# A change to a kernel

A Trainium2 kernel in Tile for eight cores. Each change is traced through the code before it is run; then its result is given, and at the end why.

## The inputs

From the reference program:

~~~python
kernel_name = 'mk_macaron_d1_jaxref_r8_e11100'
~~~

The reference program's inputs, by name, type and shape, before any split over the cores:

~~~text
L0_attn_x: bfloat16 [8, 256, 256]
L0_attn_Wq: bfloat16 [256, 2048]
L0_attn_bq: bfloat16 [2048]
L0_attn_Wk: bfloat16 [256, 2048]
L0_attn_bk: bfloat16 [2048]
L0_attn_Wv: bfloat16 [256, 2048]
L0_attn_bv: bfloat16 [2048]
L0_attn_Wo: bfloat16 [2048, 256]
L0_attn_bo: bfloat16 [256]
L0_ffn_router: bfloat16 [256, 8]
L0_ffn_w_up_gate: bfloat16 [8, 256, 352]
L0_ffn_w_down: bfloat16 [8, 176, 256]
L0_ffn_shared_w_up_gate: bfloat16 [256, 1408]
L0_ffn_shared_w_down: bfloat16 [704, 256]
~~~

## The kernel

This version passes the check below.

~~~python
import concourse.bass as bass
import concourse.tile as tile
from concourse import mybir
BF = mybir.dt.bfloat16
HF = mybir.dt.float16
F32 = mybir.dt.float32
ALU = mybir.AluOpType
AF = mybir.ActivationFunctionType
AX = mybir.AxisListType
NH = 16
SCALE = 1.0 / (128.0 ** 0.5)
CAP = 640.0
GROUP = [list(range(8))]
N_CORES = 8
def input_shard_spec():
    return {"L0_attn_x": (("core_a", "core_b", "hbm"), None, None)}
def kernel(tc: tile.TileContext, ins: dict, outs: list) -> None:
    nc = tc.nc
    V, S, G, T = nc.vector, nc.scalar, nc.gpsimd, nc.tensor
    out = outs[0]
    ET = mybir.EngineType
    def after(ins_, dep):
        tc.add_manual_dep(ins_.ins, dep.ins.name, mybir.DependencyInfo(mybir.DependencyClass.Sync, mybir.DependencyReason.DATA), reason="issue order")
    with (
        tc.tile_pool(name="const", bufs=1) as cp,
        tc.tile_pool(name="wts", bufs=1) as wp,
        tc.tile_pool(name="act", bufs=1) as ap_,
        tc.tile_pool(name="rot", bufs=3) as rp,
        tc.tile_pool(name="small", bufs=2) as sp,
        tc.tile_pool(name="pmm", bufs=5, space=bass.MemoryType.PSUM) as pmm,
        tc.tile_pool(name="pacc", bufs=1, space=bass.MemoryType.PSUM) as pacc,
        tc.tile_pool(name="ptr", bufs=2, space=bass.MemoryType.PSUM) as ptr,
        tc.manual_schedule(engines={ET.PE, ET.DVE, ET.Activation, ET.Pool, ET.SP}),
    ):
        xb = ap_.tile([128, 2, 256], BF, name="xb")
        nc.sync.dma_start(out=xb[:], in_=ins["L0_attn_x"][0].rearrange("(a p) d -> p a d", p=128))
        rt = wp.tile([128, 2, 8], BF, name="rt")
        nc.scalar.dma_start(out=rt[:], in_=ins["L0_ffn_router"].rearrange("(k p) e -> p k e", p=128))
        sgu = wp.tile([128, 2, 1408], BF, name="sgu")
        nc.sync.dma_start(out=sgu[:], in_=ins["L0_ffn_shared_w_up_gate"].rearrange("(k p) f -> p k f", p=128))
        mgu = [wp.tile([128, 8, 352], BF, name=f"mgu{k}") for k in range(2)]
        for k in range(2):
            nc.sync.dma_start(
                out=mgu[k][:], in_=ins["L0_ffn_w_up_gate"][:, k * 128 : (k + 1) * 128, :].rearrange("e p f -> p e f")
            )
        swdh = wp.tile([128, 256], BF, name="swdh")
        nc.scalar.dma_start(out=swdh[64:128, :], in_=ins["L0_ffn_shared_w_down"][640:704])
        S.preload_act_table(AF.Silu)
        swd = wp.tile([128, 5, 256], BF, name="swd")
        nc.sync.dma_start(out=swd[:], in_=ins["L0_ffn_shared_w_down"][0:640].rearrange("(k p) d -> p k d", p=128))
        mwd = wp.tile([128, 11, 256], BF, name="mwd")
        nc.sync.dma_start(out=mwd[:], in_=ins["L0_ffn_w_down"].rearrange("e i d -> (e i) d").rearrange("(p k) d -> p k d", k=11))
        mg = wp.tile([128, 2, 2, 1408], BF, name="mg")
        sh = wp.tile([128, 2, 2, 64], BF, name="sh")
        warm = cp.tile([128, 512], BF, name="warm")
        V.memset(warm[:], 0.0)
        onesm = cp.tile([128, 128], BF, name="onesm")
        G.memset(onesm[:], 1.0)
        ident = cp.tile([128, 128], HF, name="ident")
        G.affine_select(out=ident[:], in_=onesm[:], pattern=[[-1, 128]], compare_op=ALU.is_equal, fill=0.0, base=0, channel_multiplier=1)
        nhalf = cp.tile([128, 2], F32, name="nhalf")
        G.memset(nhalf[:], -0.5)
        upper = cp.tile([128, 128], BF, name="upper")
        G.affine_select(out=upper[:], in_=onesm[:], pattern=[[1, 128]], compare_op=ALU.is_gt, fill=0.0, base=0, channel_multiplier=-1)
        tri = cp.tile([128, 8], BF, name="tri")
        G.affine_select(out=tri[:], in_=onesm[:, 0:8], pattern=[[1, 8]], compare_op=ALU.is_gt, fill=0.0, base=0, channel_multiplier=-1)
        every_c = [cp.tile([128, 16], BF, name=f"every{i}") for i in range(2)]
        mine_c = [cp.tile([1, 16], BF, name=f"mine{i}") for i in range(2)]
        for i in range(2):
            G.memset(every_c[i][:], 0.0)
            G.memset(mine_c[i][:], 0.0)
        H = ap_.tile([128, 17, 256], HF, name="H")
        def late_consts():
            G.memset(swdh[0:64, :], 0.0)
            G.memset(H[0:64, 16, :], 0.0)
            G.tensor_copy(out=identb[:], in_=ident[:])
            G.affine_select(out=cmask[:], in_=warm[:, 0:128], pattern=[[-1, 128]], compare_op=ALU.is_ge, fill=-1.0e30, base=0, channel_multiplier=1)
        identb = cp.tile([128, 128], BF, name="identb")
        cmask = cp.tile([128, 128], BF, name="cmask")
        pid = V.partition_id()
        rmask = cp.tile([128, 128], BF, name="rmask")
        V.tensor_copy(out=rmask[:], in_=tri[:, bass.ds(pid, 1)].to_broadcast([128, 128]))
        wps = pmm.tile([128, 512], F32, name="ps")
        for _ in range(9):
            T.matmul(wps[:], lhsT=warm[:, 0:128], rhs=warm[:], start=True, stop=True)
        class Exchange:
            def __init__(self, outs, sems):
                self.outs = outs
                self.cm = tc.collective(replica_groups=GROUP, shared_outs=[o[:] for o in outs], sems=sems)
                self.cc = self.cm.__enter__()
            def send(self, i, dst, src, pat):
                inc = self.cc.remote_dma_broadcast_einops(dst, src, remote_sem=self.cc.sems[i], repeat=pat)
                return lambda: self.cc.wait_inc(self.cc.sems[i], inc, acquire=[self.outs[i][:]])
            def close(self):
                self.cm.__exit__(None, None, None)
        class LN:
            def __init__(self, x):
                self.x = x
                self.st = sp.tile([128, 2, 6], F32, name="st")
                self.mv = sp.tile([128, 2, 2], F32, name="mv")
                self.rs = sp.tile([128, 2], F32, name="rs")
                self.hi = ap_.tile([128, 2, 256], HF, name="hi")
                self.hT = ap_.tile([128, 2, 256], HF, name="hT")
            def stats(self, a):
                V.bn_stats(out=self.st[:, a, :], in_=self.x[:, a, :])
                V.bn_aggr(out=self.mv[:, a, :], in_=self.st[:, a, :])
            def rstd(self, a0, a1):
                V.tensor_scalar_add(self.rs[:, a0:a1], self.mv[:, a0:a1, 1], 1e-5)
                G.tensor_tensor(out=self.rs[:, a0:a1], in0=self.rs[:, a0:a1], in1=nhalf[:, a0:a1], op=ALU.pow)
            def norm(self, a, out):
                V.tensor_scalar(out=out, in0=self.x[:, a, :], scalar1=self.mv[:, a, 0:1], scalar2=self.rs[:, a : a + 1], op0=ALU.subtract, op1=ALU.mult)
            def hi_(self, a):
                self.norm(a, self.hi[:, a, :])
            def tr(self, a, eng, src=None, dst=None):
                src, dst = src or self.hi, dst or self.hT
                pt = ptr.tile([128, 2, 128], HF, name="pt")
                for k in range(2):
                    T.transpose(out=pt[:, k, :], in_=src[:, a, k * 128 : (k + 1) * 128], identity=ident[:])
                o = dst[:, :, a * 128 : (a + 1) * 128]
                if eng is V:
                    V.tensor_copy(out=o, in_=pt[:])
                else:
                    S.copy(out=o, in_=pt[:])
        def groups(n):
            sh_ = [("s", j) for j in range(5)] + [("h", 0)]
            mo_ = [("m", j) for j in range(11)]
            return [t[i : i + n] for t in (sh_, mo_) for i in range(0, len(t), n)]
        class FFN:
            def __init__(self, idx, ln):
                self.i, self.ln = idx, ln
                self.lo = ap_.tile([128, 2, 256], HF, name="lo")
                self.lT = ap_.tile([128, 2, 256], HF, name="lT")
                self.xf = ap_.tile([128, 2, 256], F32, name="xf")
                self.lg = sp.tile([128, 2, 8], F32, name="lg")
                self.top = sp.tile([128, 2, 8], F32, name="top")
                self.nav = sp.tile([128, 2], F32, name="nav")
                self.th = sp.tile([128, 2, 8], F32, name="th")
                self.sel = sp.tile([128, 2, 8], BF, name="sel")
                self.w = sp.tile([128, 2, 8], F32, name="w")
                self.wx = sp.tile([128, 2, 8, 16], HF, name="wx")
                self.rep = ap_.tile([128, 256], HF, name="rep")
                self.pp = {}
                self.py = None
            def lo_(self, a):
                self.ln.norm(a, self.xf[:, a, :])
                V.tensor_tensor(out=self.lo[:, a, :], in0=self.xf[:, a, :], in1=self.ln.hi[:, a, :], op=ALU.subtract)
            def lo_tr(self, a, eng):
                self.ln.tr(a, eng, self.lo, self.lT)
            def router(self, a):
                sl = slice(a * 128, (a + 1) * 128)
                pl = ptr.tile([128, 8], F32, name="pt")
                n = 0
                for src in (self.ln.hT, self.lT):
                    for k in range(2):
                        T.matmul(pl[:], lhsT=src[:, k, sl], rhs=rt[:, k, :], start=(n == 0), stop=(n == 3))
                        n += 1
                self.pl = pl
            def select(self, a):
                lg, top = self.lg[:, a, :], self.top[:, a, :]
                V.tensor_copy(out=lg, in_=self.pl[:])
                V.max(out=top, in_=lg)
                V.tensor_scalar(out=self.sel[:, a, :], in0=lg, scalar1=top[:, 1:2], scalar2=None, op0=ALU.is_ge)
            def nav_(self):
                V.tensor_tensor(out=self.nav[:], in0=self.top[:, :, 0], in1=self.top[:, :, 1], op=ALU.add)
                V.tensor_scalar_mul(self.nav[:], self.nav[:], -0.5)
            def counts(self):
                pc = ptr.tile([128, 8], F32, name="pt")
                for a in range(2):
                    T.matmul(pc[:], lhsT=onesm[:], rhs=self.sel[:, a, :], start=(a == 0), stop=(a == 1))
                return V.tensor_copy(out=mine_c[self.i][0:1, 0:8], in_=pc[0:1, :])
            def send(self, ex):
                i = self.i
                ex.send(0, every_c[i][0:8, :], mine_c[i][:], "R p f -> S (R p) f")()
                ex.close()
            def weights(self):
                for a in range(2):
                    S.activation(out=self.th[:, a, :], in_=self.lg[:, a, :], func=AF.Tanh, bias=self.nav[:, a : a + 1])
            def weights2(self):
                V.tensor_scalar(out=self.th[:], in0=self.th[:], scalar1=0.5, scalar2=0.5, op0=ALU.mult, op1=ALU.add)
                V.tensor_tensor(out=self.w[:], in0=self.th[:], in1=self.sel[:], op=ALU.mult)
            def replicate(self):
                pos = ptr.tile([128, 2, 8], F32, name="pt")
                ev = every_c[self.i][:, 0:8]
                T.matmul(pos[:, 0, :], lhsT=upper[:], rhs=self.sel[:, 0, :], start=True, stop=False)
                T.matmul(pos[:, 0, :], lhsT=rmask[:], rhs=ev, start=False, stop=True)
                T.matmul(pos[:, 1, :], lhsT=onesm[:], rhs=self.sel[:, 0, :], start=True, stop=False)
                T.matmul(pos[:, 1, :], lhsT=upper[:], rhs=self.sel[:, 1, :], start=False, stop=False)
                T.matmul(pos[:, 1, :], lhsT=rmask[:], rhs=ev, start=False, stop=True)
                for a in range(2):
                    V.scalar_tensor_tensor(
                        out=self.wx[:, a], in0=pos[:, a, :].unsqueeze(2).to_broadcast([128, 8, 16]), scalar=CAP,
                        in1=self.w[:, a, :].unsqueeze(2).to_broadcast([128, 8, 16]), op0=ALU.is_lt, op1=ALU.mult,
                    )
            def replicate2(self):
                prep = ptr.tile([128, 256], HF, name="pt")
                for a in range(2):
                    T.transpose(out=prep[:, a * 128 : (a + 1) * 128], in_=self.wx[:, a].rearrange("p e q -> p (e q)"), identity=ident[:])
                V.tensor_copy(out=self.rep[:], in_=prep[:])
            def lhs(self, kind, j, g, k):
                if kind == "s":
                    return sgu[:, k, g * 704 + j * 128 : g * 704 + (j + 1) * 128]
                if kind == "h":
                    return sh[:, k].rearrange("p g f -> p (g f)")
                return mg[:, k, g, :].rearrange("p (q k) -> p q k", k=11)[:, :, j]
            def up_mm(self, grp, sl):
                n = sl.stop - sl.start
                pg = pmm.tile([128, len(grp), n], F32, name="ps")
                pu = pmm.tile([128, len(grp), n], F32, name="ps")
                for g, p in ((0, pg), (1, pu)):
                    for i, (kind, j) in enumerate(grp):
                        if kind == "h" and g == 1:
                            continue
                        for k in range(2):
                            T.matmul(p[:, i, :], lhsT=self.lhs(kind, j, g, k), rhs=self.ln.hT[:, k, sl], start=(k == 0), stop=(k == 1))
                self.pp[grp[0], sl.start] = (pg, pu)
            def up_act(self, grp, sl):
                n = sl.stop - sl.start
                pg, pu = self.pp.pop((grp[0], sl.start))
                sg = rp.tile([128, len(grp), n], F32, name="sg")
                kind, j = grp[0]
                m = len(grp) - (grp[-1][0] == "h")
                b = j + (11 if kind == "s" else 0)
                S.activation(out=sg[:, 0:m, :], in_=pg[:, 0:m, :], func=AF.Silu)
                if m < len(grp):
                    S.activation(out=sg[64:128, m, :], in_=pg[0:64, m, :], func=AF.Silu)
                V.tensor_tensor(out=H[:, b : b + m, sl], in0=pu[:, 0:m, :], in1=sg[:, 0:m, :], op=ALU.mult)
                if m < len(grp):
                    V.tensor_tensor(out=H[64:128, 16, sl], in0=pg[64:128, m, :], in1=sg[64:128, m, :], op=ALU.mult)
            def up(self, grp, sl):
                self.up_mm(grp, sl)
                self.up_act(grp, sl)
            def scale(self, grp, sl):
                i, n = grp[0][1], len(grp)
                V.tensor_tensor(
                    out=H[:, i : i + n, sl], in0=H[:, i : i + n, sl],
                    in1=self.rep[:, sl].unsqueeze(1).to_broadcast([128, n, sl.stop - sl.start]), op=ALU.mult,
                )
            def down(self, a, ks):
                if self.py is None:
                    self.py = pacc.tile([128, 2, 256], F32, name="py")
                for i in ks:
                    rhs = mwd[:, i, :] if i < 11 else (swd[:, i - 11, :] if i < 16 else swdh[:])
                    T.matmul(self.py[:, a, :], lhsT=H[:, i, a * 128 : (a + 1) * 128], rhs=rhs, start=(i == 11), stop=(i == 10))
            def resid(self, a, xout):
                V.scalar_tensor_tensor(out=xout, in0=self.py[:, a, :], scalar=0.5, in1=self.ln.x[:, a, :], op0=ALU.mult, op1=ALU.add)
        SHK, MOK = list(range(11, 17)), list(range(11))
        G2, G4 = groups(2), groups(4)
        ALL, A0, A1 = slice(0, 256), slice(0, 128), slice(128, 256)
        ln1 = LN(xb)
        f1 = FFN(0, ln1)
        for a in range(2):
            ln1.stats(a)
            ln1.rstd(a, a + 1)
        ex1 = Exchange([every_c[0]], 1)
        late_consts()
        G.tensor_copy(out=sh[:], in_=sgu[:].rearrange("p k (g f) -> p k g f", g=2)[:, :, :, 640:704])
        for a in range(2):
            ln1.hi_(a)
        ln1.tr(0, V)
        ln1.tr(1, S)
        f1.lo_(0)
        f1.lo_(1)
        f1.up(G2[0], ALL)
        f1.lo_tr(0, V)
        f1.lo_tr(1, S)
        f1.router(0)
        f1.select(0)
        f1.router(1)
        f1.select(1)
        f1.nav_()
        f1.up_mm(G2[1], ALL)
        m1 = f1.counts()
        f1.weights()
        f1.send(ex1)
        ex2 = Exchange([every_c[1]], 1)
        f1.up_act(G2[1], ALL)
        f1.up_mm(G2[2], ALL)
        wq = wp.tile([128, 2, 2048], BF, name="wq")
        wk = wp.tile([128, 2, 2048], BF, name="wk")
        wv = wp.tile([128, 2, 2048], BF, name="wv")
        bias48 = wp.tile([48, 128], BF, name="bias48")
        d = nc.sync.dma_start(out=wv[:], in_=ins["L0_attn_Wv"].rearrange("(k p) f -> p k f", p=128))
        after(d, m1)
        for i, n in enumerate(("L0_attn_bq", "L0_attn_bk", "L0_attn_bv")):
            nc.sync.dma_start(out=bias48[i * 16 : (i + 1) * 16, :], in_=ins[n].rearrange("(h d) -> h d", h=16))
        nc.sync.dma_start(out=wq[:], in_=ins["L0_attn_Wq"].rearrange("(k p) f -> p k f", p=128))
        nc.sync.dma_start(out=wk[:], in_=ins["L0_attn_Wk"].rearrange("(k p) f -> p k f", p=128))
        wo = wp.tile([128, 16, 256], BF, name="wo")
        nc.sync.dma_start(out=wo[:], in_=ins["L0_attn_Wo"].rearrange("(h p) d -> p h d", p=128))
        bo1 = wp.tile([1, 256], BF, name="bo1")
        nc.sync.dma_start(out=bo1[:], in_=ins["L0_attn_bo"].rearrange("(o d) -> o d", o=1))
        V.tensor_copy(out=mg[:, 0].rearrange("p g (e f) -> p g e f", e=8), in_=mgu[0][:].rearrange("p e (g f) -> p g e f", g=2))
        f1.weights2()
        f1.up_act(G2[2], ALL)
        V.tensor_copy(out=mg[:, 1].rearrange("p g (e f) -> p g e f", e=8), in_=mgu[1][:].rearrange("p e (g f) -> p g e f", g=2))
        f1.up(G2[3], ALL)
        f1.up(G2[4], ALL)
        f1.up_mm(G2[5], ALL)
        f1.replicate()
        f1.up_act(G2[5], ALL)
        f1.up_mm(G2[6], ALL)
        f1.replicate2()
        f1.scale(G2[3], ALL)
        f1.scale(G2[4], ALL)
        f1.up_act(G2[6], ALL)
        f1.up_mm(G2[7], ALL)
        f1.scale(G2[5], ALL)
        f1.scale(G2[6], ALL)
        f1.up_act(G2[7], ALL)
        f1.up_mm(G2[8], ALL)
        f1.up_act(G2[8], ALL)
        f1.scale(G2[7], ALL)
        f1.scale(G2[8], ALL)
        S.preload_act_table(AF.Exp)
        f1.down(0, SHK)
        f1.down(0, MOK)
        x1 = ap_.tile([128, 2, 256], F32, name="x1")
        f1.resid(0, x1[:, 0, :])
        ln2 = LN(x1)
        ln2.stats(0)
        ln2.rstd(0, 1)
        f1.down(1, SHK)
        f1.down(1, MOK)
        pb = ptr.tile([128, 48], BF, name="pt")
        T.transpose(out=pb[:], in_=bias48[:], identity=identb[0:48, 0:48])
        bT = cp.tile([128, 32], F32, name="bT")
        bvT = cp.tile([128, 16], BF, name="bvT")
        ln2.hi_(0)
        ln2.tr(0, V)
        V.tensor_copy(out=bT[:], in_=pb[:, 0:32])
        V.tensor_scalar_mul(bT[:, 0:16], bT[:, 0:16], SCALE)
        V.tensor_copy(out=bvT[:], in_=pb[:, 32:48])
        f1.resid(1, x1[:, 1, :])
        ln2.stats(1)
        ln2.rstd(1, 2)
        ln2.hi_(1)
        hT = ln2.hT
        QT = ap_.tile([128, 256, 16], HF, name="QT")
        KT = ap_.tile([128, 16, 256], HF, name="KT")
        VV = ap_.tile([128, 2, 2048], HF, name="VV")
        OT = ap_.tile([128, 16, 256], HF, name="OT")
        def emit_v(a, c, eng):
            ps = pmm.tile([128, 512], F32, name="ps")
            for k in range(2):
                T.matmul(ps[:], lhsT=hT[:, k, a * 128 : (a + 1) * 128], rhs=wv[:, k, c * 512 : (c + 1) * 512], start=(k == 0), stop=(k == 1))
            o = VV[:, a, c * 512 : (c + 1) * 512]
            return (lambda: S.copy(out=o, in_=ps[:])) if eng is S else (lambda: V.tensor_copy(out=o, in_=ps[:]))
        def proj(w, j):
            ps = pmm.tile([128, 2, 256], F32, name="ps")
            for i in range(2):
                for k in range(2):
                    T.matmul(ps[:, i, :], lhsT=w[:, k, (j + i) * 128 : (j + i + 1) * 128], rhs=hT[:, k, :], start=(k == 0), stop=(k == 1))
            return ps
        def emit_q(j, eng):
            ps = proj(wq, j)
            if eng is S:
                for i in range(2):
                    S.activation(out=QT[:, :, j + i], in_=ps[:, i, :], func=AF.Identity, bias=bT[:, j + i : j + i + 1], scale=SCALE)
            else:
                V.scalar_tensor_tensor(
                    out=QT[:, :, j : j + 2].rearrange("p t j -> p j t"), in0=ps[:], scalar=SCALE,
                    in1=bT[:, j : j + 2].unsqueeze(2).to_broadcast([128, 2, 256]), op0=ALU.mult, op1=ALU.add,
                )
        def emit_k(j, eng):
            ps = proj(wk, j)
            def on_act():
                for i in range(2):
                    S.activation(out=KT[:, j + i, :], in_=ps[:, i, :], func=AF.Identity, bias=bT[:, 16 + j + i : 17 + j + i])
            def on_dve():
                V.tensor_tensor(out=KT[:, j : j + 2, :], in0=ps[:], in1=bT[:, 16 + j : 18 + j].unsqueeze(2).to_broadcast([128, 2, 256]), op=ALU.add)
            return on_act if eng is S else on_dve
        class Unit:
            def __init__(self, a, h0):
                self.a, self.h0 = a, h0
                self.n, self.sl = (4, 128) if a == 0 else (2, 256)
            def scores(self):
                a, n, sl = self.a, self.n, self.sl
                self.ps = ps = pmm.tile([128, n, sl], F32, name="ps")
                for i in range(n):
                    h = self.h0 + i
                    T.matmul(ps[:, i, :], lhsT=QT[:, 16 * h + 8 * a : 16 * h + 8 * a + 8, :], rhs=KT[:, h, 0:sl], start=True, stop=False)
                    T.matmul(ps[:, i, sl - 128 : sl], lhsT=ident[:], rhs=cmask[:], start=False, stop=True)
            def max_(self):
                self.nm = sp.tile([128, self.n], F32, name=f"nm{self.a}", bufs=4)
                V.tensor_reduce(out=self.nm[:], in_=self.ps[:], axis=AX.X, op=ALU.max, negate=True)
            def exp(self):
                self.P = rp.tile([128, self.n, self.sl], HF, name="P", bufs=4)
                self.ls = sp.tile([128, self.n], F32, name=f"ls{self.a}", bufs=4)
                for i in range(self.n):
                    S.activation(out=self.P[:, i, :], in_=self.ps[:, i, :], func=AF.Exp, bias=self.nm[:, i : i + 1], accum_out=self.ls[:, i : i + 1])
            def norm(self):
                rl = sp.tile([128, self.n], F32, name=f"rl{self.a}", bufs=4)
                V.reciprocal(out=rl[:], in_=self.ls[:])
                for i in range(self.n):
                    V.tensor_scalar(out=self.P[:, i, :], in0=self.P[:, i, :], scalar1=rl[:, i : i + 1], scalar2=None, op0=ALU.mult)
            def trans(self):
                pt = ptr.tile([128, 4, 128], HF, name="pt")
                Pf = self.P[:].rearrange("p n s -> p (n s)")
                for i in range(4):
                    T.transpose(out=pt[:, i, :], in_=Pf[:, i * 128 : (i + 1) * 128], identity=ident[:])
                self.PT = rp.tile([128, 4, 128], HF, name="PT")
                V.tensor_copy(out=self.PT[:], in_=pt[:])
            def av(self, po, off):
                PT = self.PT
                for i in range(self.n):
                    h = self.h0 + i
                    ns = self.a + 1
                    for s in range(ns):
                        T.matmul(po[:, off + i, :], lhsT=VV[:, s, h * 128 : (h + 1) * 128], rhs=PT[:, i * ns + s, :], start=(s == 0), stop=(s == ns - 1))
        def o_evac(po, a, h, n):
            S.copy(out=OT[:, h : h + n, a * 128 : (a + 1) * 128], in_=po[:, 0:n, :])
        pys = [None]
        boe = cp.tile([128, 256], HF, name="boe")
        G.memset(boe[:], 0.0)
        pbo = [None]
        def bvwo(h0):
            if h0 == 0:
                pbo[0] = pacc.tile([1, 256], F32, name="py")
            for h in range(h0, h0 + 8):
                T.matmul(pbo[0][:], lhsT=bvT[:, h : h + 1], rhs=wo[:, h, :], start=(h == 0), stop=(h == 15))
            if h0 == 8:
                V.tensor_tensor(out=boe[0:1, :], in0=pbo[0][:], in1=bo1[:], op=ALU.add)
        def emit_wo(a, h4):
            if pys[0] is None:
                pys[0] = pacc.tile([128, 2, 256], F32, name="py")
            py = pys[0][:, a, :]
            if h4 == 0:
                T.matmul(py, lhsT=onesm[:], rhs=boe[:], start=True, stop=False)
            for h in range(h4, h4 + 4):
                T.matmul(py, lhsT=OT[:, h, a * 128 : (a + 1) * 128], rhs=wo[:, h, :], start=False, stop=(h == 15))
        for c in range(4):
            emit_v(0, c, S)()
        ln2.tr(1, V)
        for j in range(0, 16, 2):
            emit_q(j, V if j % 4 == 0 else S)
        for j in (0, 2):
            emit_k(j, V if j == 0 else S)()
        us = [Unit(a, h) for a, h in ((0, 0), (1, 0), (1, 2), (0, 4), (1, 4), (1, 6), (0, 8), (0, 12), (1, 8), (1, 10), (1, 12), (1, 14))]
        K, VF = (lambda j, e: lambda: (e, emit_k(j, e))), (lambda c, e: lambda: (e, emit_v(1, c, e)))
        fills = {0: [K(4, V)], 1: [K(6, S)], 2: [VF(0, S), K(8, V)], 3: [K(10, S)], 4: [K(12, V), VF(1, S)], 5: [K(14, S)], 7: [VF(2, S)], 8: [VF(3, V)]}
        x2 = ap_.tile([128, 2, 256], F32, name="x2")
        ln3 = LN(x2)
        f2 = FFN(1, ln3)
        def x2_a(a):
            V.tensor_tensor(out=x2[:, a, :], in0=pys[0][:, a, :], in1=x1[:, a, :], op=ALU.add)
            ln3.stats(a)
            ln3.rstd(a, a + 1)
        pre = {
            6: lambda: bvwo(0),
            7: lambda: bvwo(8),
            8: lambda: emit_wo(0, 0),
            9: lambda: emit_wo(0, 4),
            10: lambda: emit_wo(0, 8),
        }
        post = {
            11: lambda: (emit_wo(0, 12), x2_a(0)),
            12: lambda: (emit_wo(1, 0), emit_wo(1, 4), ln3.hi_(0), ln3.tr(0, V)),
            13: lambda: (f2.up_mm(G4[0], A0), emit_wo(1, 8)),
        }
        NU = len(us)
        for i in range(NU + 3):
            if i in pre:
                pre[i]()
            late = []
            for f in fills.get(i, ()):
                e, ev = f()
                if e is S:
                    ev()
                else:
                    late.append(ev)
            if i < NU:
                us[i].scores()
                us[i].max_()
                us[i].exp()
                if i == NU - 1:
                    S.preload_act_table(AF.Silu)
            for ev in late:
                ev()
            if 1 <= i <= NU:
                us[i - 1].norm()
            if 2 <= i <= NU + 1:
                us[i - 2].trans()
            if i >= 3:
                u = us[i - 3]
                po = pmm.tile([128, 4, 128], F32, name="ps")
                u.av(po, 0)
                o_evac(po, u.a, u.h0, u.n)
            if i in post:
                post[i]()
        f2.up_mm(G4[1], A0)
        emit_wo(1, 12)
        x2_a(1)
        f2.up_act(G4[0], A0)
        f2.lo_(0)
        f2.up_mm(G4[2], A0)
        f2.lo_tr(0, S)
        f2.up_act(G4[1], A0)
        ln3.hi_(1)
        ln3.tr(1, V)
        f2.router(0)
        f2.lo_(1)
        f2.up_mm(G4[3], A0)
        f2.up_act(G4[2], A0)
        f2.select(0)
        f2.lo_tr(1, S)
        f2.router(1)
        f2.select(1)
        f2.nav_()
        f2.up_mm(G4[4], A0)
        f2.counts()
        f2.weights()
        f2.send(ex2)
        f2.up_act(G4[3], A0)
        f2.weights2()
        f2.up_act(G4[4], A0)
        f2.up(G4[0], A1)
        f2.up(G4[1], A1)
        f2.up_mm(G4[2], A1)
        f2.replicate()
        f2.up_act(G4[2], A1)
        f2.up_mm(G4[3], A1)
        f2.replicate2()
        for g in G4[2:]:
            f2.scale(g, A0)
        f2.down(0, SHK)
        f2.up_act(G4[3], A1)
        f2.down(0, MOK)
        f2.up_mm(G4[4], A1)
        xo = [ap_.tile([128, 256], BF, name=f"xo{a}") for a in range(2)]
        f2.scale(G4[2], A1)
        f2.resid(0, xo[0][:])
        f2.up_act(G4[4], A1)
        f2.scale(G4[3], A1)
        f2.scale(G4[4], A1)
        f2.down(1, SHK)
        f2.down(1, MOK)
        f2.resid(1, xo[1][:])
        every = [ap_.tile([128, 8, 256], BF, name=f"evx{a}") for a in range(2)]
        ov = out.rearrange("r (a p) d -> a p r d", p=128)
        ex3 = Exchange(every, 2)
        for a in range(2):
            ex3.send(a, every[a][:], xo[a][:], "R p f -> S p R f")()
        ex3.close()
        for a in range(2):
            (nc.sync if a == 0 else nc.scalar).dma_start(out=ov[a], in_=every[a][:])
~~~

## The check

Each version is built for the chip and then run in the instruction-level simulator with its race detector on. The run must end, and the outputs must be finite and agree with the reference within bounds. A version can fail by a data race, a semaphore race, a deadlock, NaN or inf, wrong values, a read of memory that it has not written, or a refusal by the build. The simulator fills memory that was never written with NaN and refuses most reads of bytes that still belong to an earlier tile. Tile gives a tile its slot at its first write; tiles of one tag take their slots in the order in which the code first writes them, while other ready work may be reordered; a deadlock over slots is found when the kernel is built.

## Change 1, to the kernel above

~~~diff
--- before.py
+++ after.py
@@ -80,9 +80,11 @@
         pid = V.partition_id()
         rmask = cp.tile([128, 128], BF, name="rmask")
         V.tensor_copy(out=rmask[:], in_=tri[:, bass.ds(pid, 1)].to_broadcast([128, 128]))
-        wps = pmm.tile([128, 512], F32, name="ps")
-        for _ in range(9):
-            T.matmul(wps[:], lhsT=warm[:, 0:128], rhs=warm[:], start=True, stop=True)
+        def warm_up(n):
+            wps = pacc.tile([128, 512], F32, name="py")
+            for _ in range(n):
+                T.matmul(wps[:], lhsT=warm[:, 0:128], rhs=warm[:], start=True, stop=True)
+        warm_up(10)
         class Exchange:
             def __init__(self, outs, sems):
                 self.outs = outs
@@ -140,7 +142,7 @@
                 self.wx = sp.tile([128, 2, 8, 16], HF, name="wx")
                 self.rep = ap_.tile([128, 256], HF, name="rep")
                 self.pp = {}
-                self.py = None
+                self.py = {}
             def lo_(self, a):
                 self.ln.norm(a, self.xf[:, a, :])
                 V.tensor_tensor(out=self.lo[:, a, :], in0=self.xf[:, a, :], in1=self.ln.hi[:, a, :], op=ALU.subtract)
@@ -236,22 +238,22 @@
                     in1=self.rep[:, sl].unsqueeze(1).to_broadcast([128, n, sl.stop - sl.start]), op=ALU.mult,
                 )
             def down(self, a, ks):
-                if self.py is None:
-                    self.py = pacc.tile([128, 2, 256], F32, name="py")
+                if a not in self.py:
+                    self.py[a] = (pacc if a == 0 else pmm).tile([128, 256], F32, name="py" if a == 0 else "ps")
                 for i in ks:
                     rhs = mwd[:, i, :] if i < 11 else (swd[:, i - 11, :] if i < 16 else swdh[:])
-                    T.matmul(self.py[:, a, :], lhsT=H[:, i, a * 128 : (a + 1) * 128], rhs=rhs, start=(i == 11), stop=(i == 10))
+                    T.matmul(self.py[a][:], lhsT=H[:, i, a * 128 : (a + 1) * 128], rhs=rhs, start=(i == 11), stop=(i == 10))
             def resid(self, a, xout):
-                V.scalar_tensor_tensor(out=xout, in0=self.py[:, a, :], scalar=0.5, in1=self.ln.x[:, a, :], op0=ALU.mult, op1=ALU.add)
+                V.scalar_tensor_tensor(out=xout, in0=self.py[a][:], scalar=0.5, in1=self.ln.x[:, a, :], op0=ALU.mult, op1=ALU.add)
         SHK, MOK = list(range(11, 17)), list(range(11))
         G2, G4 = groups(2), groups(4)
         ALL, A0, A1 = slice(0, 256), slice(0, 128), slice(128, 256)
+        ex1 = Exchange([every_c[0]], 1)
         ln1 = LN(xb)
         f1 = FFN(0, ln1)
         for a in range(2):
             ln1.stats(a)
             ln1.rstd(a, a + 1)
-        ex1 = Exchange([every_c[0]], 1)
         late_consts()
         G.tensor_copy(out=sh[:], in_=sgu[:].rearrange("p k (g f) -> p k g f", g=2)[:, :, :, 640:704])
         for a in range(2):
@@ -273,8 +275,8 @@
         f1.weights()
         f1.send(ex1)
         ex2 = Exchange([every_c[1]], 1)
-        f1.up_act(G2[1], ALL)
         f1.up_mm(G2[2], ALL)
+        warm_up(6)
         wq = wp.tile([128, 2, 2048], BF, name="wq")
         wk = wp.tile([128, 2, 2048], BF, name="wk")
         wv = wp.tile([128, 2, 2048], BF, name="wv")
@@ -289,25 +291,30 @@
         nc.sync.dma_start(out=wo[:], in_=ins["L0_attn_Wo"].rearrange("(h p) d -> p h d", p=128))
         bo1 = wp.tile([1, 256], BF, name="bo1")
         nc.sync.dma_start(out=bo1[:], in_=ins["L0_attn_bo"].rearrange("(o d) -> o d", o=1))
-        V.tensor_copy(out=mg[:, 0].rearrange("p g (e f) -> p g e f", e=8), in_=mgu[0][:].rearrange("p e (g f) -> p g e f", g=2))
+        def mg_copy(k):
+            V.tensor_copy(out=mg[:, k].rearrange("p g (e f) -> p g e f", e=8), in_=mgu[k][:].rearrange("p e (g f) -> p g e f", g=2))
+        mg_copy(0)
+        mg_copy(1)
+        f1.up_act(G2[1], ALL)
         f1.weights2()
+        f1.up_mm(G2[3], ALL)
         f1.up_act(G2[2], ALL)
-        V.tensor_copy(out=mg[:, 1].rearrange("p g (e f) -> p g e f", e=8), in_=mgu[1][:].rearrange("p e (g f) -> p g e f", g=2))
-        f1.up(G2[3], ALL)
-        f1.up(G2[4], ALL)
+        f1.up_mm(G2[4], ALL)
+        f1.up_act(G2[3], ALL)
+        f1.replicate()
+        f1.up_act(G2[4], ALL)
         f1.up_mm(G2[5], ALL)
-        f1.replicate()
+        f1.replicate2()
+        f1.scale(G2[3], ALL)
         f1.up_act(G2[5], ALL)
         f1.up_mm(G2[6], ALL)
-        f1.replicate2()
-        f1.scale(G2[3], ALL)
         f1.scale(G2[4], ALL)
         f1.up_act(G2[6], ALL)
         f1.up_mm(G2[7], ALL)
         f1.scale(G2[5], ALL)
-        f1.scale(G2[6], ALL)
         f1.up_act(G2[7], ALL)
         f1.up_mm(G2[8], ALL)
+        f1.scale(G2[6], ALL)
         f1.up_act(G2[8], ALL)
         f1.scale(G2[7], ALL)
         f1.scale(G2[8], ALL)
@@ -315,21 +322,21 @@
         f1.down(0, SHK)
         f1.down(0, MOK)
         x1 = ap_.tile([128, 2, 256], F32, name="x1")
+        pb = ptr.tile([128, 48], BF, name="pt")
+        T.transpose(out=pb[:], in_=bias48[:], identity=identb[0:48, 0:48])
+        bT = cp.tile([128, 32], F32, name="bT")
+        bvT = cp.tile([128, 16], BF, name="bvT")
+        V.tensor_copy(out=bT[:], in_=pb[:, 0:32])
+        V.tensor_copy(out=bvT[:], in_=pb[:, 32:48])
+        V.tensor_scalar_mul(bT[:, 0:16], bT[:, 0:16], SCALE)
         f1.resid(0, x1[:, 0, :])
         ln2 = LN(x1)
         ln2.stats(0)
         ln2.rstd(0, 1)
         f1.down(1, SHK)
         f1.down(1, MOK)
-        pb = ptr.tile([128, 48], BF, name="pt")
-        T.transpose(out=pb[:], in_=bias48[:], identity=identb[0:48, 0:48])
-        bT = cp.tile([128, 32], F32, name="bT")
-        bvT = cp.tile([128, 16], BF, name="bvT")
         ln2.hi_(0)
         ln2.tr(0, V)
-        V.tensor_copy(out=bT[:], in_=pb[:, 0:32])
-        V.tensor_scalar_mul(bT[:, 0:16], bT[:, 0:16], SCALE)
-        V.tensor_copy(out=bvT[:], in_=pb[:, 32:48])
         f1.resid(1, x1[:, 1, :])
         ln2.stats(1)
         ln2.rstd(1, 2)
@@ -389,10 +396,9 @@
                 for i in range(self.n):
                     S.activation(out=self.P[:, i, :], in_=self.ps[:, i, :], func=AF.Exp, bias=self.nm[:, i : i + 1], accum_out=self.ls[:, i : i + 1])
             def norm(self):
-                rl = sp.tile([128, self.n], F32, name=f"rl{self.a}", bufs=4)
+                rl = sp.tile([128, self.n], HF, name=f"rl{self.a}", bufs=4)
                 V.reciprocal(out=rl[:], in_=self.ls[:])
-                for i in range(self.n):
-                    V.tensor_scalar(out=self.P[:, i, :], in0=self.P[:, i, :], scalar1=rl[:, i : i + 1], scalar2=None, op0=ALU.mult)
+                V.tensor_tensor(out=self.P[:], in0=self.P[:], in1=rl[:].unsqueeze(2).to_broadcast([128, self.n, self.sl]), op=ALU.mult)
             def trans(self):
                 pt = ptr.tile([128, 4, 128], HF, name="pt")
                 Pf = self.P[:].rearrange("p n s -> p (n s)")
@@ -430,14 +436,16 @@
                 T.matmul(py, lhsT=OT[:, h, a * 128 : (a + 1) * 128], rhs=wo[:, h, :], start=False, stop=(h == 15))
         for c in range(4):
             emit_v(0, c, S)()
+        bvwo(0)
         ln2.tr(1, V)
         for j in range(0, 16, 2):
             emit_q(j, V if j % 4 == 0 else S)
-        for j in (0, 2):
-            emit_k(j, V if j == 0 else S)()
-        us = [Unit(a, h) for a, h in ((0, 0), (1, 0), (1, 2), (0, 4), (1, 4), (1, 6), (0, 8), (0, 12), (1, 8), (1, 10), (1, 12), (1, 14))]
+        for j in range(0, 8, 2):
+            emit_k(j, V if j % 4 == 0 else S)()
+        emit_v(1, 0, V)()
+        us = [Unit(a, h) for a, h in ((0, 0), (1, 0), (0, 4), (1, 2), (0, 8), (1, 4), (0, 12), (1, 6), (1, 8), (1, 10), (1, 12), (1, 14))]
         K, VF = (lambda j, e: lambda: (e, emit_k(j, e))), (lambda c, e: lambda: (e, emit_v(1, c, e)))
-        fills = {0: [K(4, V)], 1: [K(6, S)], 2: [VF(0, S), K(8, V)], 3: [K(10, S)], 4: [K(12, V), VF(1, S)], 5: [K(14, S)], 7: [VF(2, S)], 8: [VF(3, V)]}
+        fills = {0: K(8, V), 1: K(10, S), 2: K(12, V), 3: K(14, S), 4: VF(1, V), 5: VF(2, S), 6: VF(3, V)}
         x2 = ap_.tile([128, 2, 256], F32, name="x2")
         ln3 = LN(x2)
         f2 = FFN(1, ln3)
@@ -445,36 +453,34 @@
             V.tensor_tensor(out=x2[:, a, :], in0=pys[0][:, a, :], in1=x1[:, a, :], op=ALU.add)
             ln3.stats(a)
             ln3.rstd(a, a + 1)
-        pre = {
-            6: lambda: bvwo(0),
-            7: lambda: bvwo(8),
-            8: lambda: emit_wo(0, 0),
-            9: lambda: emit_wo(0, 4),
-            10: lambda: emit_wo(0, 8),
-        }
         post = {
-            11: lambda: (emit_wo(0, 12), x2_a(0)),
-            12: lambda: (emit_wo(1, 0), emit_wo(1, 4), ln3.hi_(0), ln3.tr(0, V)),
-            13: lambda: (f2.up_mm(G4[0], A0), emit_wo(1, 8)),
+            5: lambda: bvwo(8),
+            7: lambda: emit_wo(0, 0),
+            8: lambda: emit_wo(0, 4),
+            9: lambda: emit_wo(0, 8),
+            10: lambda: emit_wo(0, 12),
+            11: lambda: (x2_a(0), emit_wo(1, 0)),
+            12: lambda: (emit_wo(1, 4), ln3.hi_(0), ln3.tr(0, V)),
+            13: lambda: (f2.up_mm(G4[0], A0), f2.lo_(0), emit_wo(1, 8)),
+            14: lambda: (f2.lo_tr(0, S), f2.up_act(G4[0], A0), f2.router(0)),
         }
         NU = len(us)
+        pend = None
         for i in range(NU + 3):
-            if i in pre:
-                pre[i]()
-            late = []
-            for f in fills.get(i, ()):
-                e, ev = f()
-                if e is S:
-                    ev()
-                else:
-                    late.append(ev)
+            late = None
             if i < NU:
                 us[i].scores()
                 us[i].max_()
+            if pend:
+                o_evac(*pend)
+                pend = None
+            if i in fills:
+                e, ev = fills[i]()
+            if i < NU:
                 us[i].exp()
                 if i == NU - 1:
                     S.preload_act_table(AF.Silu)
-            for ev in late:
+            if i in fills:
                 ev()
             if 1 <= i <= NU:
                 us[i - 1].norm()
@@ -484,55 +490,52 @@
                 u = us[i - 3]
                 po = pmm.tile([128, 4, 128], F32, name="ps")
                 u.av(po, 0)
-                o_evac(po, u.a, u.h0, u.n)
+                pend = (po, u.a, u.h0, u.n)
+            if i == NU + 2:
+                o_evac(*pend)
             if i in post:
                 post[i]()
         f2.up_mm(G4[1], A0)
         emit_wo(1, 12)
+        f2.up_act(G4[1], A0)
+        f2.select(0)
         x2_a(1)
-        f2.up_act(G4[0], A0)
-        f2.lo_(0)
         f2.up_mm(G4[2], A0)
-        f2.lo_tr(0, S)
-        f2.up_act(G4[1], A0)
+        f2.up_act(G4[2], A0)
+        f2.up_mm(G4[3], A0)
         ln3.hi_(1)
         ln3.tr(1, V)
-        f2.router(0)
         f2.lo_(1)
-        f2.up_mm(G4[3], A0)
-        f2.up_act(G4[2], A0)
-        f2.select(0)
-        f2.lo_tr(1, S)
+        f2.up_mm(G4[4], A0)
+        f2.lo_tr(1, V)
         f2.router(1)
+        f2.up_act(G4[3], A0)
         f2.select(1)
         f2.nav_()
-        f2.up_mm(G4[4], A0)
+        f2.up_act(G4[4], A0)
+        f2.up_mm(G4[0], A1)
         f2.counts()
         f2.weights()
         f2.send(ex2)
-        f2.up_act(G4[3], A0)
+        f2.up_act(G4[0], A1)
         f2.weights2()
-        f2.up_act(G4[4], A0)
-        f2.up(G4[0], A1)
         f2.up(G4[1], A1)
-        f2.up_mm(G4[2], A1)
+        f2.up(G4[2], A1)
+        f2.up(G4[3], A1)
+        f2.down(0, SHK)
         f2.replicate()
-        f2.up_act(G4[2], A1)
-        f2.up_mm(G4[3], A1)
+        f2.up_mm(G4[4], A1)
         f2.replicate2()
         for g in G4[2:]:
             f2.scale(g, A0)
-        f2.down(0, SHK)
-        f2.up_act(G4[3], A1)
         f2.down(0, MOK)
-        f2.up_mm(G4[4], A1)
+        f2.up_act(G4[4], A1)
+        f2.down(1, SHK)
         xo = [ap_.tile([128, 256], BF, name=f"xo{a}") for a in range(2)]
         f2.scale(G4[2], A1)
         f2.resid(0, xo[0][:])
-        f2.up_act(G4[4], A1)
         f2.scale(G4[3], A1)
         f2.scale(G4[4], A1)
-        f2.down(1, SHK)
         f2.down(1, MOK)
         f2.resid(1, xo[1][:])
         every = [ap_.tile([128, 8, 256], BF, name=f"evx{a}") for a in range(2)]
~~~

### Trace

1. The hunks, in order.
   - Warm-up: the `wps` tile leaves `pmm` tag "ps" for `pacc` tag "py". `warm_up(10)` runs at the start and `warm_up(6)` runs later.
   - `self.py` becomes a dict. `py[0]` is a `pacc` "py" tile [128,256] and `py[1]` is a `pmm` "ps" tile.
   - `ex1` opens before the `ln1` statistics.
   - FFN 1: `mg_copy(0)` and `mg_copy(1)` come together, and `up_mm`, `up_act`, `replicate` and `scale` are reordered.
   - The bias transpose `pb` and the writes of `bT` and `bvT` move ahead of `resid(0)`.
   - `Unit.norm`: `rl` becomes fp16, and one broadcast `tensor_tensor` replaces the loop.
   - Attention: `bvwo(0)` is earlier, four `emit_k` and one `emit_v(1, 0, V)` come first, and the unit order, `fills`, `post` and the deferred `o_evac` through `pend` change.
   - FFN 2: the order of `up`, `select`, `router`, `down` and `scale` changes.

2. Tag "py" has one slot. First writes come in this order: `warm_up(10)`, `warm_up(6)`, f1 `py[0]`, `pbo`, `pys`, f2 `py[0]`. Is each earlier tile finished before the next is first written?
   - The warm tiles have no reader and end with their last matmul.
   - f1 `py[0]` ends at `f1.resid(0, ...)`, which precedes `bvwo(0)`.
   - `pbo` ends at the add into `boe` inside `bvwo(8)`, at `post[5]`. `pys` is first written by `emit_wo(0, 0)` at `post[7]`.
   - `pys` ends at `x2_a(1)`, well before `f2.down(0, SHK)`.

   No first write waits on a later line.

3. Accumulation groups. The Trainium skill's PSUM page says a matmul with `first_mm` clears the written-bits of the whole bank on the quadrants it writes.
   - f1 and f2 `py[0]` and `py[1]` now sit in different banks, so `down(1, SHK)` cannot disturb an open group of `a=0`. In FFN 2, `down(0, MOK)` comes after `replicate` and `up_mm`: those use `ptr` and `pmm`.
   - `start=(i == 11)` is the first k of `SHK`, and `stop=(i == 10)` is the last of `MOK`.
   - `pbo` stays open from before the loop to `post[5]`, alone in its bank.
   - `pys` holds both halves. The `a=0` group closes in `emit_wo(0, 12)` at `post[10]`. The `a=1` group starts in `emit_wo(1, 0)` at `post[11]`, after `x2_a(0)` in the same tuple. Bits are cleared, not data, and the `a=0` half is complete.

4. Slots of "ps", five, in FFN 1. `manual_schedule` names all five engines, so program order is the order per engine; a cycle needs a sixth live tile in that order.
   - G2[1] and G2[2] pending: 4 tiles. `up_act(G2[1])` leaves 2, and `up_mm(G2[3])` makes 4.
   - `up_act(G2[2])` leaves 2, and `up_mm(G2[4])` makes 4. The next two `up_act` calls bring it to 0.
   - After that at most 2 are live, and `py[1]` is taken with the others released.

   The peak is 4 of 5.

5. FFN 1 data order.
   - G2[3] is the first "m" group and reads `mg`; both copies precede `f1.up_mm(G2[3], ALL)`.
   - `weights2` precedes `replicate`, which reads `self.w`.
   - `scale` runs once for each of G2[3] to G2[8], each after its own `up_act` and after `replicate2`. For example, `scale(G2[6])` now follows `up_mm(G2[8])`, and `up_act(G2[6])` is earlier.
   - All precede `down(0, MOK)`. No group is scaled twice or missed.

6. `ex1` opened early. Could a peer's write into `every_c[0]` meet the local memset? `G.memset(every_c[i][:], 0.0)` stands above the constructor, and the tile is a declared `shared_outs`. Opening needs nothing from `ln1`, so the Pool `pow` behind it is not part of a cycle between cores. The source of `tc.collective` is not printed. `late_consts()` already stood between open and send, so Pool work there is not a new kind of use.

7. Bias block. `pb` takes one "pt" slot. `bias48`, `identb` and `ident` are written above it. `bT` is copied and then its first 16 columns are scaled; `bvT` is copied from `pb[:, 32:48]`. `emit_q`, `emit_k` and `bvwo` all come later. Closed.

8. `norm`. `ls` is F32, a sum of exponentials whose largest is 1, so it lies in about [1, 256] and `1/ls` is at least about 0.0039, a normal fp16. The added relative error is about 2^-11, the size of the rounding `P` already has. The `tensor_tensor` operands are [128,n,sl] in SBUF from partition 0, with `rl` at step 0 in the last dim; in-place access is element by element. The VectorE page puts compute at fp32 and `tensor_tensor` at two streams, so the form is legal. A reciprocal accumulates nothing, so a low-precision accumulation check has no object here. The Trainium skill does not say that fp16 output is barred.

9. Keys and values by unit. Before the loop, `range(0, 8, 2)` gives KT heads 0 to 7.
   - Fills K(8), K(10), K(12), K(14) are evacuated at i = 0, 1, 2, 3.
   - Unit 2 is (0,4): heads 4–7, present. Unit 4 is (0,8): heads 8–11, present from i = 1. Unit 6 is (0,12): heads 12–15, present from i = 3. Units 8 to 11 come later.
   - `VV` of `a=1`: chunk 0 (heads 0–3) comes before the loop; chunks 1, 2, 3 at i = 4, 5, 6. Unit 1 is consumed at i = 4 (heads 0,1), unit 5 at i = 8 (heads 4,5), unit 8 at i = 11 (heads 8,9).

   `fills[i]()` returns the pair `(e, ev)`, matching the unpacking. Each (a, h0) appears once.

10. `pend` and OT. The `av` of unit u is at i = u+3 and its evacuation at i = u+4, before `post`; the last is drained by `if i == NU + 2`, i = 14.
    - `emit_wo(0, 0)` at 7: unit 0 evacuated at 4. `(0, 4)` at 8: unit 2 at 6. `(0, 8)` at 9: unit 4 at 8.
    - `(0, 12)` at 10: unit 6 has `av` at 9 and evacuation at 10, before `post[10]`. This is a tight one, and `o_evac(*pend)` stands above it.
    - `(1, 0)` at 11: units 1 and 3, evacuated at 5 and 7. `(1, 4)` at 12: units 5 and 7, at 9 and 11. `(1, 8)` at 13: units 8 and 9, at 12 and 13. `(1, 12)` after the loop: units 10 and 11, both at 14.

    Every head is written first.

11. "ps" slots in the loop. At `scores(i)` the pending `po` and the new score tile are live, 2; the evacuation leaves 1, the fill makes 2, then `exp` and `ev` release both. `post[13]` adds 2 to one pending `po`, 3. `post[14]` releases the pair by `up_act(G4[0], A0)`. After the loop the peak is 4, G4[3] with G4[4]. `P` with 4 buffers holds units i-2, i-1, i, and `PT` with 3 holds two.

12. FFN 2 order.
    - `hi_(0)` and `tr(0)` at 12, `lo_(0)` at 13, `lo_tr(0)` and `router(0)` at 14. `select(0)` reads `self.pl` before `router(1)` replaces it.
    - Single-buffered `hT` of `ln3` is first written at 12; the last read of ln2's `hT` is the fill at i = 6.
    - "pt" holds `pl` plus at most one other tile.
    - The Silu preload at i = 11 follows the last `exp`.
    - `up(G4[...], A1)` follows `ln3.tr(1, V)`. The three A0 scales precede `down(0, MOK)`, and each A1 scale follows its `up_act` and precedes `down(1, MOK)`.

13. Weighing. No step left a fault open. The riskiest new access is `emit_wo(0, 12)` reading OT of unit 6 in the iteration that evacuates it, closed by `o_evac(*pend)` earlier in that iteration. The fp16 `rl` is next, and its range closes it. The forecast is that the version passes; the remaining doubt is the unseen collective code and builder checks on fp16 output.

Verdict before the run: it passes the check (chance of passing: 88 in 100).

### Result

The version was refused by the build.

~~~text
ValueError: Not accumulating in float32! This might be a precision bug. Fix or silence `with nc.allow_low_precision(reason=...):`
~~~

## Trying a fix

The message refuses an instruction for not accumulating in float32; it names neither line nor tile, so the line must come from the diff. The only change that newly gives an instruction a narrower output than float32 is in `Unit.norm`: `rl` becomes `HF`, and `V.reciprocal(out=rl[:], in_=self.ls[:])` writes it. The passing version ran the same reciprocal with an F32 `rl`. The multiply is an unlikely cause, since `scale` and `up_act` already build `V.tensor_tensor` with fp16 outputs. Step 8 bounded the rounding correctly but decided that the precision check had no object in a reciprocal. The builder evidently goes by the output dtype there. Declaring `rl` F32 supplies a float32 output at the source and keeps the single broadcast multiply. No other `V.reciprocal` is printed, and the `V.tensor_reduce` into `nm` already writes F32.

~~~diff
--- before.py
+++ after.py
@@ -397,5 +397,5 @@
                     S.activation(out=self.P[:, i, :], in_=self.ps[:, i, :], func=AF.Exp, bias=self.nm[:, i : i + 1], accum_out=self.ls[:, i : i + 1])
             def norm(self):
-                rl = sp.tile([128, self.n], HF, name=f"rl{self.a}", bufs=4)
+                rl = sp.tile([128, self.n], F32, name=f"rl{self.a}", bufs=4)
                 V.reciprocal(out=rl[:], in_=self.ls[:])
                 V.tensor_tensor(out=self.P[:], in0=self.P[:], in1=rl[:].unsqueeze(2).to_broadcast([128, self.n, self.sl]), op=ALU.mult)
~~~

The reciprocal again has the float32 output that the passing kernel had, so the refusal should go. The multiply now mixes fp16 `P` with float32 `rl`; `weights2` already mixes float32 `th` with bf16 `sel` in one `tensor_tensor`. The `rl` tags keep their former size in `small`. The remaining risk is a fault that the early refusal hid, in the reordered attention or FFN 2 or in the earlier opening of `ex1`; the recounted slots and data order show none. Chance of passing: 88 in 100.

The patched version passed the check.

The run confirms that the F32 `rl` removes the refusal and that nothing in the rest of the change fails the check; the patched version was not run on a chip. The patch cures the fault for the check, since the reciprocal's output really is float32 again. It gives up the fp16 `rl` but keeps the single broadcast multiply. No try guessed at left-out lines.

## Why change 1 failed

The rule that decides the case is the builder's: outside a `with nc.allow_low_precision(reason=...):` block it refuses a Vector `reciprocal` whose output is narrower than float32, although the instruction sums nothing. It rests on the message together with the patched version, which differs from the refused one only in the dtype of `rl`. Before the change that F32 `rl` met the rule. The multiply's fp16 output in `P` builds in the patched version, so the guard does not bar every fp16 output.

On a chip. The build refuses this version, so no program exists and nothing reaches a chip.

The trace in hindsight. Step 8 went wrong. It reached the right line and the right check, then closed it with "a low-precision accumulation check has no object here". That infers the guard's scope from the word accumulation, and the step also took the absence of a known rule for permission.

What was printed before the run offered only a hint. The check counts "a refusal by the build" as a failure without naming this guard, and the diff changes the output of `V.reciprocal` from F32 to HF, where the passing kernel kept F32. The guard's list of instructions is not printed, so suspicion was available and certainty was not.

The numeric range in step 8 was right, but it answers accuracy, not the builder. Step 13 repeats the error when it says of the fp16 `rl` that "its range closes it", although it does leave "builder checks on fp16 output" as a remaining doubt. The refusal bears that doubt out.

To carry over. When a change narrows the output of a Vector `reciprocal` from F32 to fp16 outside a `with nc.allow_low_precision(reason=...):` block, which the message offers, expect the builder's float32 guard to refuse it, even though nothing is summed and the values fit fp16. An F32 output, with the narrowing left to the multiply that follows, meets the guard.
